# A change to a kernel

A Trainium2 kernel in raw Bass. Each change is traced through the code before it is run; then its result is given, and at the end why.

## The inputs

The reference program's inputs, by name, type and shape:

~~~text
L0_attn_x: float32 [2, 1024, 256]
L0_attn_Wqkv: float32 [256, 768]
L0_attn_Wproj: float32 [256, 256]
L0_attn_lambda_q1: float32 [8]
L0_attn_lambda_k1: float32 [8]
L0_attn_lambda_q2: float32 [8]
L0_attn_lambda_k2: float32 [8]
L0_ffn_w_router: float32 [256]
L0_ffn_wq: float32 [256, 2048]
L0_ffn_bq: float32 [2048]
L0_ffn_wk: float32 [256, 1024]
L0_ffn_bk: float32 [1024]
L0_ffn_wv: float32 [256, 1024]
L0_ffn_bv: float32 [1024]
L0_ffn_wo: float32 [2048, 256]
L0_ffn_w_gate: float32 [256, 1024]
L0_ffn_w_up: float32 [256, 1024]
L0_ffn_w_down: float32 [1024, 256]
L0_ffn_ln1_w: float32 [256]
L0_ffn_ln2_w: float32 [256]
L1_attn_memory: float32 [256, 128]
L1_attn_Wq: float32 [1024, 256]
L1_attn_Wk: float32 [1024, 128]
L1_attn_Wv: float32 [1024, 128]
L1_attn_Wo: float32 [256, 1024]
L1_attn_log_beta: float32 [8]
L1_attn_g_state: float32 [256]
L1_attn_b_state: float32 [256]
L1_attn_g_mem: float32 [128]
L1_attn_b_mem: float32 [128]
L1_ffn_W_fc: float32 [1024, 256]
L1_ffn_W_proj: float32 [256, 1024]
~~~

## The kernel

This version passes the check below. Parts that the changes do not touch are left out, as marked.

~~~python
from contextlib import ExitStack
import numpy as np
import concourse.bass as bass
from concourse import mybir
F32 = mybir.dt.float32
BF16 = mybir.dt.bfloat16
ALU = mybir.AluOpType
ACT = mybir.ActivationFunctionType
AX = mybir.AxisListType
ds = bass.ds
P = 128
B, T, D = 2, 1024, 256
NT = B * T // P
TB = T // P
KC = D // P
GT = 4
NG = NT // GT
LN_EPS = 1e-5
# ... lines 19 to 42 left out
def hold(eng, sem, value, passed):
    eng.wait_ge(sem, value)
    if not isinstance(value, int):
        eng.sem_inc(passed, 1)
class Semaphores:
    def __init__(self, nc, ctx, prefix=""):
        self.nc, self.ctx, self.prefix, self.made = nc, ctx, prefix, []
    def __call__(self, name):
        self.made.append(self.ctx.enter_context(self.nc.semaphore(self.prefix + name)))
        return self.made[-1]
    def clear(self):
        with self.nc.Block() as block:
            @block.gpsimd
            def _(pool):
                for s in self.made:
                    pool.sem_clear(s)
class Count:
    def __init__(self, eng, sem):
        self.eng, self.sem, self.n, self.base = eng, sem, 0, 0
    def step(self, ins):
        ins.then_inc(self.sem, 1)
        self.n += 1
        return ins
    def join(self):
        self.eng.wait_ge(self.sem, self.base + self.n)
    def link(self, ins):
        self.step(ins)
        self.join()
def attention_inputs(nc, K, w_qkv_in, x_in, lam_in):
    X, ident, qk_parts, VA = K.X, K.ident, K.qk_parts, K.VA
    with ExitStack() as ctx:
        sb = lambda n, s, d=F32: ctx.enter_context(nc.sbuf_tensor(n, s, d))
        sem = Semaphores(nc, ctx)
        w = sb("a0_w", [P, KC, 3 * D])
        xn = sb("a0_xn", [P, GT, D])
        xT = sb("a0_xT", [P, KC, GT * P])
        stats = sb("a0_stats", [P, NT, 6])
        mv = sb("a0_mv", [P, NT, 2])
        rstd = sb("a0_rstd", [P, NT])
        mhalf = K.mhalf
# ... lines 83 to 86 left out
        turned = ctx.enter_context(nc.psum_tensor("a0_turned", [P, KC, GT * P], F32))
# ... lines 88 to 90 left out
        s_ident, s_rstd, s_pool, s_dve, s_act = (sem("a0_s_ident"), sem("a0_s_rstd"), sem("a0_s_pool"),
                                                 sem("a0_s_dve"), sem("a0_s_act"))
        s_stat = sem("a0_s_stat")
        s_xn, s_turned, s_xT, s_qk, s_v = sem("a0_s_xn"), sem("a0_s_turned"), sem("a0_s_xT"), sem("a0_s_qk"), sem("a0_s_v")
# ... lines 95 to 97 left out
        block = ctx.enter_context(nc.Block())
# ... lines 99 to 106 left out
            def in_order(g):
                hold(sp, s_lo, 4 * g + 4, K.s_held)
                sp.dma_start(qk_parts.rearrange("j s c t -> c (j s) t")[:, :, ds(g * GT * P, GT * P)],
                             parts[:].rearrange("p j s t -> p (j s) t")).then_inc(s_parts, 16)
                hold(sp, s_parts, 16 * g + 16, K.s_held)
# ... lines 112 to 136 left out
            def in_order(g):
                for j in range(4):
                    hold(pool, s_rest, 4 * g + j + 1, K.s_held)
                    pool.tensor_copy(parts[:, j, 1, :], rest[:, j, :]).then_inc(s_mid, 1)
# ... lines 141 to 147 left out
        def _(dve):
# ... lines 149 to 167 left out
            def normal(g):
                dve.wait_ge(s_turned, g)
                for k in range(GT):
                    dve.tensor_scalar(xn[:, k, :], X[:, ds(g * GT + k, 1), :], mv[:, ds(g * GT + k, 1), 0],
                                      rstd[:, ds(g * GT + k, 1)], ALU.subtract, ALU.mult).then_inc(s_xn, 1)
# ... lines 173 to 191 left out
        def _(act):
            act.wait_ge(s_lame, 1)
            act.activation(lam_s[:, 2:4], lam_s[:, 0:2], ACT.Exp).then_inc(s_lame, 1)
            def in_order(g):
                act.wait_ge(s_turned, g + 1)
                act.wait_ge(s_v, g)
                act.activation(xT[:], turned[:], ACT.Copy).then_inc(s_xT, 1)
                act.wait_ge(s_parts, 16 * g)
                for j in range(4):
                    act.wait_ge(s_qk, 4 * g + j + 1)
                    act.activation(parts[:, j, 0, :], qk_ps[:, j, :], ACT.Copy).then_inc(s_hi, 1)
            in_order(0)
            with act.Fori(1, NG) as g:
                in_order(g)
# ... lines 206 to 232 left out
def attention_heads(nc, K):
# ... lines 234 to 238 left out
    with ExitStack() as ctx:
        sb = lambda n, s, d=F32: ctx.enter_context(nc.sbuf_tensor("a1_" + n, s, d))
        ps = lambda n, s, d=F32: ctx.enter_context(nc.psum_tensor("a1_" + n, s, d))
        sem = Semaphores(nc, ctx, "a1_")
# ... lines 243 to 253 left out
        sq, ms, r = sb("sq", [P, NT, VD0]), sb("ms", [P, NT]), K.rms
        nat, sc, OT, misc = ps("nat", [P, 2, 512]), ps("sc", [P, 3, 512]), ps("OT", [P, T]), ps("misc", [P, 512])
        W, G = K.W_raw, 2 * NWG // H0
# ... lines 257 to 266 left out
        block = ctx.enter_context(nc.Block())
# ... lines 268 to 314 left out
        def _(pool):
# ... lines 316 to 319 left out
            def outputs(h):
# ... lines 321 to 334 left out
            def ternary(h):
# ... lines 336 to 339 left out
                link = lambda ins: (e.step(ins), hold(pool, s_tern, e.base + e.n, K.s_held))
# ... lines 341 to 357 left out
            def period(h):
                if h.next(1).exists():
                    values_of(h.next(1))
                for n in DIAG_CHUNKS:
# ... lines 362 to 364 left out
                    col, last = 0, None
                    for kt, q0, w in PROB_CHUNKS[n]:
                        if q0 == kt * P:
                            v = PT[:, n % 3, :, col:col + P]
                            last = pool.affine_select(out=v, in_=v, compare_op=ALU.is_ge, fill=0.0, base=0,
# ... lines 370 to 386 left out
        def _(dve):
            dve.memset(mpart[:], NEG).then_inc(s_mdve, 1)
            dve.wait_ge(s_mdve, 1)
            def unit_maxima(h, u):
# ... lines 391 to 395 left out
                src = nat[:, u % 2, 0:cnt * w].rearrange("p (a w) -> p a w", a=cnt)
# ... lines 397 to 401 left out
            def split(h):
# ... lines 403 to 416 left out
            def outputs(h):
                dve.wait_ge(s_ons, h.count(2, 2))
                dve.wait_ge(s_tn, h.count(1, 1))
                dve.reciprocal(rec[:], ONS[:, :, :, VD0]).then_inc(s_rec, 1)
                dve.wait_ge(s_rec, h.count(2, 1))
                dve.tensor_scalar(rec[:, :, 2:4], rec[:, :, 2:4], K.neglam[:, 0:1], None, ALU.mult).then_inc(s_rec, 1)
            def squares(h):
                dve.wait_ge(s_sq, h.count(1, 1))
                dve.tensor_reduce(ms[:], sq[:], AX.X, ALU.add).then_inc(s_sum, 1)
                dve.wait_ge(s_sum, h.count(1, 1))
                c = (1.0 - LAMBDA_INIT) ** -2
                dve.tensor_scalar(r[:, :, ds(h.n, 1)].rearrange("p t a -> p (t a)"), ms[:], c / VD0, c * LN_EPS, ALU.mult,
                                  ALU.add).then_inc(s_ms, 1)
            def period(h):
                first, second = h.next(1), h.next(2)
# ... lines 432 to 458 left out
        def _(act):
# ... lines 460 to 467 left out
            def period(h):
                last = h.next(-1)
# ... lines 470 to 489 left out
        def _(pe):
# ... lines 491 to 510 left out
            def maxima(h):
                first, second = h.next(1), h.next(2)
# ... lines 513 to 564 left out
            def period(h):
                last, between = h.next(-1), maxima(h)
# ... lines 567 to 587 left out
            last = Head(0, H0 - 1)
# ... lines 589 to 592 left out
def add_normalised(nc, ctx, K, name, semaphore):
    sb = lambda n, s, d=F32: ctx.enter_context(nc.sbuf_tensor(f"{name}_{n}", s, d))
    sem = lambda n: semaphore(f"{name}_{n}")
    stats, mv, rstd, ys = sb("stats", [P, GT, 6]), sb("mv", [P, GT, 2]), sb("rstd", [P, GT]), sb("ys", [P, GT, D])
    s_stat, s_mv, s_var, s_rstd, s_ys, s_add = (sem("s_stat"), sem("s_mv"), sem("s_var"), sem("s_rstd"), sem("s_ys"),
                                                sem("s_add"))
    class Tail:
        added = s_add
        scaled = s_ys
        def vector(self, dve, y_ps, g, between=None):
            for k in range(GT):
                dve.bn_stats(stats[:, k, :], y_ps[:, k, :]).then_inc(s_stat, 1)
            hold(dve, s_stat, GT * g + GT, K.s_held)
            for k in range(GT):
                dve.bn_aggr(mv[:, k, :], stats[:, k, :]).then_inc(s_mv, 1)
# ... lines 608 to 610 left out
            dve.wait_ge(s_add, g)
            for k in range(GT):
                dve.tensor_scalar(ys[:, k, :], y_ps[:, k, :], mv[:, k, 0:1], rstd[:, k:k + 1], ALU.subtract,
                                  ALU.mult).then_inc(s_ys, 1)
        def gpsimd(self, pool, g):
            hold(pool, s_mv, GT * g + GT, K.s_held)
            hold(pool, s_ys, GT * g, K.s_held)
            pool.tensor_scalar(rstd[:], mv[:, :, 1], LN_EPS, None, ALU.add).then_inc(s_var, 1)
            pool.wait_ge(s_var, g + 1)
            pool.tensor_tensor(rstd[:], rstd[:], K.mhalf[:, 0:GT], ALU.pow).then_inc(s_rstd, 1)
            pool.wait_ge(s_ys, GT * g + GT)
            x = K.X[:, ds(g * GT, GT), :]
            pool.tensor_tensor(x, x, ys[:], ALU.add).then_inc(s_add, 1)
    return Tail()
def attention_output(nc, K):
    DIFF = K.DIFF
    with ExitStack() as ctx:
        sb = lambda n, s, d=F32: ctx.enter_context(nc.sbuf_tensor(n, s, d))
        sem = Semaphores(nc, ctx)
        r = K.rms
        dn = sb("a2_dn", [P, GT, D])
        dT = sb("a2_dT", [P, KC, GT * P])
# ... lines 633 to 644 stand in the diff
            def scaled(g):
                dve.wait_ge(s_turned, g)
                for k in range(GT):
                    dve.tensor_tensor(dn[:, k, :].rearrange("p (h d) -> p h d", h=H0),
                                      DIFF[:, ds(g * GT + k, 1), :, :].rearrange("p t h d -> p (t h) d"),
                                      r[:, ds(g * GT + k, 1), :].rearrange("p t (h a) -> p (t h) a", a=1)
                                      .broadcast_to([P, H0, VD0]), ALU.mult).then_inc(s_dn, 1)
            def in_order(g, last=False):
                if not last:
                    scaled(g + 1)
                dve.wait_ge(s_y, g + 1)
                tail.vector(dve, y_ps, g)
            scaled(0)
            in_order(0)
            with dve.Fori(1, NG - 1) as g:
                in_order(g)
            in_order(NG - 1, last=True)
        @block.gpsimd
        def _(pool):
            def in_order(g):
                tail.gpsimd(pool, g)
            in_order(0)
            with pool.Fori(1, NG) as g:
# ... lines 668 to 680 stand in the diff
                pe.wait_ge(s_dn, GT * g + GT)
                pe.wait_ge(s_dT, g)
                for k in range(GT):
                    for m in range(KC):
                        ins = pe.transpose(turned[:, m, k * P:(k + 1) * P], dn[:, k, m * P:(m + 1) * P], K.ident[:])
                ins.then_inc(s_turned, 1)
            def in_order(g, last=False):
                pe.wait_ge(s_dT, g + 1)
                pe.wait_ge(tail.scaled, GT * g)
                for k in range(GT):
                    for m in range(KC):
                        ins = pe.matmul(y_ps[:, k, :], dT[:, m, k * P:(k + 1) * P], K.w_proj[:, m, :],
                                        start=(m == 0), stop=(m == KC - 1))
# ... lines 694 to 704 stand in the diff
    K.lam_in, K.neglam = sb("lam_in", [P, 4, HD0]), sb("neglam", [P, 1])
    K.QS, K.KS = sb("QS", [P, 3, 2, B * T], BF16), sb("KS", [P, 3, 2, B * T], BF16)
    K.rms = sb("rms", [P, NT, H0])
    K.W_raw = sb("W_raw", [P, 2 * NWG, WG])
    K.s_ffn = ctx.enter_context(nc.semaphore("s_ffn"))
    K.qk_parts = nc.dram_tensor("qk_parts", [4, 3, P, B * T], BF16, kind="Internal").ap()
TOPK = T // 8
S = B * TOPK
# ... lines 713 to 721 left out
def route(nc, K, w):
    HS, ET, SEL = K.HS, K.ET, K.SEL
    with ExitStack() as ctx:
        sb = lambda n, s, d=F32: ctx.enter_context(nc.sbuf_tensor(n, s, d))
        ps = lambda n, s, d=F32: ctx.enter_context(nc.psum_tensor(n, s, d))
        sem = Semaphores(nc, ctx)
        stats, mv, rstd = sb("b0_stats", [P, NT, 6]), sb("b0_mv", [P, NT, 2]), sb("b0_rstd", [P, NT])
# ... lines 729 to 735 left out
        before = sb("b0_before", [P, P])
# ... lines 737 to 744 left out
        (s_st, s_mv, s_rstd, s_hs, s_sc, s_spr, s_srow, s_hit, s_tot, s_sel, s_rank, s_rc, s_e, s_et, s_etc, s_g, s_gc, s_pool,
         s_cst) = (
            sem("b0_" + n) for n in "st mv rstd hs sc spr srow hit tot sel rank rc e et etc g gc pool cst".split())
        brow, s_brow, s_bt = sb("b0_brow", [H1 + KV1, 2, HD1]), sem("b0_brow_s"), sem("b0_bt")
        ctx.callback(sem.clear)
        block = ctx.enter_context(nc.Block())
        @block.sync
        def _(sp):
            load_routed(sp, K, w, ROUTED_LOADS[:1])
            hh = HD1 // 2
            for r0, n, src in ((0, H1, w["bq"]), (H1, KV1, w["bk"])):
                rows = src.rearrange("(h d) -> h d", d=HD1)
                sp.dma_start(brow[r0:r0 + n, 0, :], rows).then_inc(s_brow, 16)
                sp.dma_start(brow[r0:r0 + n, 1, 0:hh], rows[:, hh:HD1]).then_inc(s_brow, 16)
                sp.dma_start(brow[r0:r0 + n, 1, hh:HD1], rows[:, 0:hh]).then_inc(s_brow, 16)
            load_routed(sp, K, w, ROUTED_LOADS[1:])
# ... lines 761 to 835 left out
        def _(act):
            act.wait_ge(s_bt, 1)
            for k, dst in enumerate((K.b_qk, K.b_qk_sw)):
                act.activation(dst[:], r_ps[:, 128 * (k + 1):128 * (k + 1) + H1 + KV1], ACT.Copy).then_inc(s_bt, 1)
            for q in range(4):
                act.wait_ge(s_et, q + 1)
                act.activation(ET[:, 4 * q:4 * q + 4, :], et_ps[:, 4 * q:4 * q + 4, :], ACT.Copy).then_inc(s_etc, 1)
# ... lines 843 to 881 left out
def routed_ffn(nc, K):
    XS, ROPE = K.XS, K.ROPE
    NQ = H1 + KV1
    with ExitStack() as ctx:
        sb = lambda n, s, d=F32: ctx.enter_context(nc.sbuf_tensor(n, s, d))
        ps = lambda n, s, d=F32: ctx.enter_context(nc.psum_tensor(n, s, d))
        sem = Semaphores(nc, ctx)
        sq = sb("b1_sq", [P, B, D])
        rs = sb("b1_rs", [P, B])
        h = sb("b1_h", [P, B, D])
        hT = sb("b1_hT", [P, KC, S])
# ... lines 893 to 907 left out
        y_ps = ps("b1_y", [P, B, D])
# ... lines 909 to 912 left out
        block = ctx.enter_context(nc.Block())
# ... lines 914 to 949 left out
        def _(dve):
# ... lines 951 to 965 left out
            def outputs(g):
                dve.wait_ge(s_o, g + 1)
                dve.tensor_copy(aT[:, 2 * g:2 * g + 2, :].rearrange("p h s -> p (h s)"), o_ps[:]).then_inc(s_oc, 1)
# ... lines 969 to 1042 left out
        def _(pe):
            turn_h(pe, 0)
            pe.wait_ge(s_hT, 1)
            for u in range(NQ):
                if u in (0, H1):
                    pe.wait_ge(K.s_loaded["w_q" if u == 0 else "w_k"], 16)
                W = K.w_q if u < H1 else K.w_k
# ... lines 1050 to 1081 left out
            def turn(g):
                pe.wait_ge(s_pn, g + 1)
                if g >= 1:
                    pe.wait_ge(s_ptc, g)
                for e in range(2):
                    for n in range(3):
                        ins = pe.transpose(t_ps[:, e, n * P:(n + 1) * P], prob[:, g % 2, e, n * P:(n + 1) * P],
                                           K.ident[:])
                ins.then_inc(s_pt, 1)
# ... lines 1091 to 1137 left out
def routed_output(nc, K):
    with ExitStack() as ctx:
        sem = Semaphores(nc, ctx)
        y_ps = ctx.enter_context(nc.psum_tensor("b2_y", [P, 2, GT, D], F32))
        out = ctx.enter_context(nc.sbuf_tensor("b2_out", [P, GT, D], F32))
        s_y, s_o = sem("b2_y_"), sem("b2_o_")
        tail = add_normalised(nc, ctx, K, "b2t", sem)
        ctx.callback(sem.clear)
        block = ctx.enter_context(nc.Block())
        @block.tensor
        def _(pe):
            for g in range(NG):
                if g >= 2:
                    pe.wait_ge(s_o, GT * (g - 1))
                for k in range(GT):
                    t = g * GT + k
                    ins = pe.matmul(y_ps[:, g % 2, k, :], K.ET[:, t, :], K.GX[:, t // TB, :], start=True, stop=True)
                ins.then_inc(s_y, 1)
        @block.vector
        def _(dve):
            for g in range(NG):
                dve.wait_ge(s_y, g + 1)
                dve.wait_ge(tail.scaled, GT * g)
                for k in range(GT):
                    t = g * GT + k
                    dve.scalar_tensor_tensor(out=out[:, k, :], in0=K.HS[:, t, :], scalar=K.NSEL[:, t:t + 1],
                                             in1=y_ps[:, g % 2, k, :], op0=ALU.mult, op1=ALU.add).then_inc(s_o, 1)
                dve.wait_ge(s_o, GT * g + GT)
                tail.vector(dve, out, g)
        @block.gpsimd
        def _(pool):
            for g in range(NG):
                tail.gpsimd(pool, g)
# ... lines 1171 to 1180 left out
    sb = lambda n, s, d=F32: ctx.enter_context(nc.sbuf_tensor(n, s, d))
    K.w_q, K.w_k, K.w_v = sb("w_q", [P, KC, H1 * HD1]), sb("w_k", [P, KC, KV1 * HD1]), sb("w_v", [P, KC, KV1 * HD1])
    K.w_o = sb("w_o", [P, H1 * HD1 // P, D])
    K.w_gate, K.w_up, K.w_down = sb("w_gate", [P, KC, FF1]), sb("w_up", [P, KC, FF1]), sb("w_down", [P, FF1 // P, D])
    K.w_router, K.ln1, K.ln2, K.b_v = sb("w_router", [P, D]), sb("ln1", [P, D]), sb("ln2", [P, D]), sb("b_v", [P, KV1 * HD1])
    K.rope_tab = sb("rope_tab", [P, TB, 2 * HD1])
    K.routed = dict(w_router=K.w_router, ln1=K.ln1, rope_tab=K.rope_tab, w_q=K.w_q, w_k=K.w_k, b_v=K.b_v, w_v=K.w_v, w_o=K.w_o,
                    ln2=K.ln2, w_gate=K.w_gate, w_up=K.w_up, w_down=K.w_down)
    K.s_loaded = {n: ctx.enter_context(nc.semaphore("loaded_" + n)) for n in ROUTED_LOADS}
    K.b_qk, K.b_qk_sw = sb("b_qk", [P, H1 + KV1]), sb("b_qk_sw", [P, H1 + KV1])
    K.HS, K.ET = sb("HS", [P, NT, D]), sb("ET", [P, NT, P])
    K.SCORE, K.SEL, K.NSEL = sb("SCORE", [P, NT]), sb("SEL", [P, NT]), sb("NSEL", [P, NT])
    K.XS, K.GX, K.ROPE = sb("XS", [P, B, D + 1]), sb("GX", [P, B, D]), sb("ROPE", [P, 2, S])
STEPS, H2, HD2, NMEM, MD = 3, 8, 128, 256, 128
MC = NMEM // P
ROUNDS = 3
def memory_products(nc, K, w):
    with ExitStack() as ctx:
        sb = lambda n, s, d=F32: ctx.enter_context(nc.sbuf_tensor("c0_" + n, s, d))
        sem = Semaphores(nc, ctx, "c0_")
        mem, WkT, WvT, WoT, Wq = K.memory, K.WkT, K.WvT, K.WoT, K.Wq
        stats, mv, rstd, mn, mnT = (sb("stats", [P, MC, 6]), sb("mv", [P, MC, 2]), sb("rstd", [P, MC]),
# ... lines 1203 to 1210 left out
        s_st, s_pool, s_rs, s_mn, s_T, s_mT, s_kv, s_kvc, s_pr, s_prc, s_beta, s_trs, s_t = (
            sem(n) for n in "st pool rs mn T mT kv kvc pr prc beta trs t".split())
        ctx.callback(sem.clear)
        block = ctx.enter_context(nc.Block())
        @block.sync
        def _(sp):
            load_memory(sp, K, w)
# ... lines 1218 to 1296 left out
def memory_attention(nc, K):
    NR = ROUNDS
    UNITS = len(UNIT_TILES)
# ... lines 1300 to 1303 left out
    SCORE_BANKS, TURN_BANKS = 3, 2
    LAST = NR + 2
    tile_of, step_of, unit_at, before = UNIT_TILES, [], {}, []
# ... lines 1307 to 1312 left out
    outputs, output_end, k, n, p = {}, [], 0, 0, 0
# ... lines 1314 to 1330 left out
    with ExitStack() as ctx:
        sb = lambda n, s, d=F32: ctx.enter_context(nc.sbuf_tensor("c1_" + n, s, d))
        ps = lambda n, s: ctx.enter_context(nc.psum_tensor("c1_" + n, s, F32))
        sem = Semaphores(nc, ctx, "c1_")
        xs, hT, ys = sb("xs", [P, 2, D]), sb("hT", [P, 2, KC, P]), sb("ys", [P, 2, D])
# ... lines 1336 to 1341 left out
        ystat, ymv, yr, ynm = sb("ystat", [P, 2, 6]), sb("ymv", [P, 2, 2]), sb("yr", [P, 2]), sb("ynm", [P, 2])
        z_ps, T_ps, y_ps, h_ps = ps("z", [P, SCORE_BANKS, 512]), ps("T", [P, TURN_BANKS, 512]), ps("y", [P, 2, 512]), ps("h", [P, 512])
        s_ra, s_rp = [sem(f"ra{r}") for r in range(NR + 1)], [sem(f"rp{r}") for r in range(NR + 1)]
        (s_z, s_zc, s_max, s_first, s_tau0, s_stat, s_chain, s_tau, s_T, s_w, s_xs, s_hps, s_hT, s_y, s_yst, s_yp, s_yr, s_ys,
         s_add) = (sem(n) for n in "z zc max first tau0 stat chain tau T w xs hps hT y yst yp yr ys add".split())
        ctx.callback(sem.clear)
        block = ctx.enter_context(nc.Block())
        def split(i, h):
            return R[:, slot(i), h // 2, :].rearrange("p (n e) -> p n e", e=2)[:, :, h % 2]
# ... lines 1351 to 1361 left out
        def wait_slot(eng, i):
            if step_of[i] == 0 and slot_of[tile_of[i]][1] is not None:
                eng.wait_ge(s_y, finish.index(slot_of[tile_of[i]][1]) + 1)
# ... lines 1365 to 1367 left out
            else:
                eng.wait_ge(s_ra[r], by_act(i, r) + act_heads(i, r).index(h) + 1)
        @block.sync
# ... lines 1371 to 1377 stand in the diff
                tile, step = tile_of[i], step_of[i]
                if step == 0:
                    pe.wait_ge(s_hT, KC * (tile + 1))
                for b in banks:
# ... lines 1382 to 1386 left out
                    for e in range(2):
                        h = 2 * b + e
                        for m in range(2):
                            L, G = (hT[:, tile % 2, m, :], K.M) if step == 0 else (weights(i, h, m), K.G)
                            ins = pe.matmul(z_ps[:, n % SCORE_BANKS, e * NMEM:(e + 1) * NMEM], L, G[:, m, h, :], start=(m == 0), stop=(m == 1))
                    ins.then_inc(s_z, 1)
            def transposes(i, banks):
                for b in banks:
# ... lines 1395 to 1403 left out
                    ins.then_inc(s_T, 1)
            def products(some):
                for k, n in some:
                    i = unit_at[finish[k], STEPS - 1]
                    if n == 0:
                        pe.wait_ge(s_w, 4 * i + 4)
                        if k >= 2:
                            pe.wait_ge(s_ys, k - 1)
                    h, m = divmod(n, MC)
                    ins = pe.matmul(y_ps[:, k % 2, 0:D], weights(i, h, m), K.VO[:, m, h, :], start=(n == 0), stop=(n == 15))
                    if n == 15:
                        ins.then_inc(s_y, 1)
            def turn(tile):
                pe.wait_ge(s_xs, tile + 1)
                if tile >= 1:
                    pe.wait_ge(s_hT, KC * tile)
                for m in range(KC):
                    ins = pe.transpose(h_ps[:, m * P:(m + 1) * P], xs[:, tile % 2, m * P:(m + 1) * P], K.ident[:])
                ins.then_inc(s_hps, 1)
# ... lines 1423 to 1436 left out
        def _(act):
# ... lines 1438 to 1445 left out
            def squares(i):
                for b in range(4):
                    n = 4 * i + b
                    act.wait_ge(s_T, n + 1)
                    act.activation(R[:, slot(i), b, :], T_ps[:, n % TURN_BANKS, :], ACT.Square).then_inc(s_w, 1)
# ... lines 1451 to 1512 left out
        def _(dve):
# ... lines 1514 to 1560 left out
            def next_thresholds(p):
# ... lines 1562 to 1584 left out
                if p - LAST >= 0:
                    last = min(p - LAST, UNITS - 1)
# ... lines 1587 to 1591 left out
            for p in range(FIRST, END):
                first = first_threshold(p - 1) if exists(p - 1) else iter(())
                for r in range(NR):
# ... lines 1595 to 1597 left out
                    if r == 0 and p - 1 in output_end:
                        k = output_end.index(p - 1)
                        dve.wait_ge(s_y, k + 1)
                        dve.bn_stats(ystat[:, k % 2, :], y_ps[:, k % 2, 0:D]).then_inc(s_yst, 1)
                    if r == 1 and p - 1 in output_end:
                        k = output_end.index(p - 1)
                        dve.wait_ge(s_yst, 2 * k + 1)
                        if k >= 2:
                            dve.wait_ge(s_yr, k - 1)
                        dve.bn_aggr(ymv[:, k % 2, :], ystat[:, k % 2, :]).then_inc(s_yst, 1)
                    if r == 1 and p - 2 in output_end:
                        k = output_end.index(p - 2)
                        dve.wait_ge(s_ys, k + 1)
                        dve.tensor_tensor(K.X[:, finish[k], :], K.X[:, finish[k], :], ys[:, k % 2, :], ALU.add).then_inc(s_add, 1)
                    if r == 1 and p + 2 in begin:
# ... lines 1613 to 1615 left out
                        dve.tensor_scalar(xs[:, tile % 2, :], K.X[:, tile, :], K.x_mean[:, tile:tile + 1],
                                          K.x_rstd[:, tile:tile + 1], ALU.subtract, ALU.mult).then_inc(s_xs, 1)
# ... lines 1618 to 1620 left out
                if exists(p):
                    for n, _ in enumerate(largest(p)):
# ... lines 1623 to 1627 left out
UNIT_TILES = (0, 1, 2, 3, 4, 5, 0, 1, 2, 3, 6, 7, 5, 0, 2, 1, 6, 7, 3, 4, 5, 8, 6, 9, 10, 4, 11, 7, 12, 8, 9, 13, 14, 10, 11, 15, 12, 9,
              13, 14, 11, 15, 10, 8, 13, 12, 14, 15)
ROOT_SLOPE, ROOT_AT_0 = 0.5 * 8.0 ** -0.5, 0.5 * 8.0 ** 0.5
# ... lines 1631 to 1637 stand in the diff
def alloc_memory_inputs(nc, ctx, K):
    sb = lambda n, s, d=F32: ctx.enter_context(nc.sbuf_tensor(n, s, d))
    K.memory, K.WkT, K.WvT = sb("memory", [P, MC, MD]), sb("WkT", [P, H2 * HD2]), sb("WvT", [P, H2 * HD2])
    K.WoT, K.Wq = sb("WoT", [P, H2, D]), sb("Wq", [P, H2, D])
    K.g_mem, K.b_mem, K.beta = sb("g_mem", [P, 1]), sb("b_mem", [P, 1]), sb("beta", [P, H2])
    K.s_mem = ctx.enter_context(nc.semaphore("s_mem"))
def load_memory(sp, K, w):
    row = lambda a, n_: a.rearrange("(a n) -> a n", a=1).broadcast_to([P, n_])
    col = lambda a, m=0: a.rearrange("(p a) -> p a", a=1)[m * P:(m + 1) * P, :]
    K.MEM_LOADS = 0
    for dst, src in ((K.memory[:], w["memory"].rearrange("(c p) d -> p c d", p=P)), (K.g_mem[:], col(w["g_mem"])),
# ... lines 1649 to 1651 left out
                     *((dst[:, m:m + 1], col(w[n], m)) for dst, n in ((K.g_state, "g_state"), (K.b_state, "b_state"))
                       for m in range(KC))):
        sp.dma_start(dst, src).then_inc(K.s_mem, 16)
        K.MEM_LOADS += 1
FF3, WG = 1024, 64
HC = FF3 // P
NWG = D * FF3 // P // WG
# ... lines 1659 to 1860 stand in the diff
                     w[name].rearrange("(c p) n -> p c n", p=P)).then_inc(K.s_ffn, 16)
class Shared:
    pass
def sandwich(nc, w, out):
    K = Shared()
    with ExitStack() as ctx:
        sb = lambda n, s, d=F32: ctx.enter_context(nc.sbuf_tensor(n, s, d))
        K.X, K.ident, K.ident_bf, K.mask = (sb("X", [P, NT, D]), sb("ident", [P, P]), sb("ident_bf", [P, P], BF16),
                                            sb("mask", [P, P], BF16))
# ... lines 1870 to 1876 stand in the diff
            alloc_attention(nc, stage, K)
            K.w_proj_in = w["L0_attn_Wproj"]
            attention_inputs(nc, K, w["L0_attn_Wqkv"], w["L0_attn_x"], [w["L0_attn_lambda_" + n] for n in ("q1", "k1", "q2", "k2")])
            attention_heads(nc, K)
            attention_output(nc, K)
        with ExitStack() as stage:
            alloc_routed(nc, stage, K)
# ... lines 1884 to 1887 left out
        with ExitStack() as stage:
            alloc_memory(nc, stage, K)
            with ExitStack() as inputs:
                alloc_memory_inputs(nc, inputs, K)
# ... lines 1892 to 1899 stand in the diff
    from concourse.bass_utils import run_bass_kernel_spmd
    layouts = dict(inputs)
    for n in ("Wk", "Wv", "Wo"):
        layouts[f"L1_attn_{n}T"] = np.asarray(layouts.pop("L1_attn_" + n)).T
# ... lines 1904 to 1914 left out
~~~

## The check

Each version is built for the chip and then run in the instruction-level simulator with its race detector on. The run must end, and the outputs must be finite and agree with the reference within bounds. A version can fail by a data race, a semaphore race, a deadlock, NaN or inf, wrong values, a read of memory that it has not written, or a refusal by the build. The simulator fills memory that was never written with NaN and refuses most reads of bytes that still belong to an earlier tile. The race detector takes semaphore waits and drains, with what follows from them, as order. Queue order serves between TensorE's matmuls and transposes, except in the row-tile case below; on another engine it does not order a compute instruction's write after an earlier compute instruction's read, whatever the distance. It also counts as data races, when nothing orders them, two engines on one PSUM bank and 32-partition quadrant, reads included; two matmuls from different row tiles of one tiling mode into one bank and quadrant; and two Pool instructions in which different Q7 cores both read or both write the same 16 partitions, the cores being counted from each operand's start partition. A wait on an engine's compute instruction covers its earlier compute instructions. Most reads of SBUF or PSUM bytes last written under another tensor's name are refused, padding included.

## Change 1, to the kernel above

~~~diff
--- before.py
+++ after.py
@@ -633,12 +633,18 @@
         turned = ctx.enter_context(nc.psum_tensor("a2_turned", [P, KC, GT * P], F32))
         y_ps = ctx.enter_context(nc.psum_tensor("a2_y", [P, GT, D], F32))
         s_dn, s_turned, s_dT, s_y = sem("a2_dn_"), sem("a2_turned_"), sem("a2_dT_"), sem("a2_y_")
+        s_wT, s_wc = sem("a2_wT_"), sem("a2_wc_")
+        W_T = sb("a2_W_T", [P, 2, 2 * HC * P])
+        w_ps = ctx.enter_context(nc.psum_tensor("a2_w", [P, 4, 512], F32))
+        W1T, W2T = W_T[:, 0].rearrange("p (m f) -> p m f", m=KC), W_T[:, 1].rearrange("p (u d) -> p u d", u=HC)
+        BLOCKS = ((0, 1, 2), (3, 4, 5), (6, 7), ())
         tail = add_normalised(nc, ctx, K, "a2t", sem)
         ctx.callback(sem.clear)
         block = ctx.enter_context(nc.Block())
         @block.sync
         def _(sp):
-            sp.dma_start(K.ternary, K.W_raw[:]).then_inc(K.s_ternary, 16)
+            sp.wait_ge(s_wc, 8)
+            sp.dma_start(K.ternary, W_T[:]).then_inc(K.s_ternary, 16)
             sp.wait_ge(K.s_ternary, 16)
         @block.vector
         def _(dve):
@@ -668,13 +674,18 @@
                 in_order(g)
         @block.scalar
         def _(act):
-            def in_order(g):
+            def copy_d(g):
                 act.wait_ge(s_turned, g + 1)
                 act.wait_ge(s_y, g)
                 act.activation(dT[:], turned[:], ACT.Copy).then_inc(s_dT, 1)
-            in_order(0)
-            with act.Fori(1, NG) as g:
-                in_order(g)
+            copy_d(0)
+            for g in range(NG):
+                if g + 1 < NG:
+                    copy_d(g + 1)
+                for q in BLOCKS[g]:
+                    act.wait_ge(s_wT, q + 1)
+                    dst = W1T[:, :, q * 256:(q + 1) * 256] if q < 4 else W2T[:, 2 * (q - 4):2 * (q - 4) + 2, :]
+                    act.activation(dst, w_ps[:, q % 4, :].rearrange("p (m r) -> p m r", m=2), ACT.Copy).then_inc(s_wc, 1)
         @block.tensor
         def _(pe):
             def turn(g):
@@ -694,11 +705,22 @@
                 ins.then_inc(s_y, 1)
                 if not last:
                     turn(g + 1)
+            w1 = K.W_raw[:, 0:NWG, :].rearrange("p (c g) k -> p c (g k)", c=HC)
+            w2 = K.W_raw[:, NWG:2 * NWG, :].rearrange("p (c g) k -> p c (g k)", c=KC)
+            def turn_weights(q):
+                if q >= 4:
+                    pe.wait_ge(s_wc, q - 3)
+                for a in range(2):
+                    for b in range(2):
+                        src = (w1[:, 2 * q + b, a * P:(a + 1) * P] if q < 4 else
+                               w2[:, b, (2 * (q - 4) + a) * P:(2 * (q - 4) + a + 1) * P])
+                        ins = pe.transpose(w_ps[:, q % 4, (2 * a + b) * P:(2 * a + b + 1) * P], src, K.ident[:])
+                ins.then_inc(s_wT, 1)
             turn(0)
-            in_order(0)
-            with pe.Fori(1, NG - 1) as g:
-                in_order(g)
-            in_order(NG - 1, last=True)
+            for g in range(NG):
+                in_order(g, last=(g == NG - 1))
+                for q in BLOCKS[g]:
+                    turn_weights(q)
 def alloc_attention(nc, ctx, K):
     sb = lambda n, s, d=F32: ctx.enter_context(nc.sbuf_tensor(n, s, d))
     K.VA, K.w_proj, K.DIFF = sb("VA", [P, NT, H0, 2 * VD0]), sb("w_proj", [P, KC, D]), sb("DIFF", [P, NT, H0, VD0])
@@ -1371,7 +1393,7 @@
         def _(sp):
             sp.wait_ge(s_z, 4 * (begin[-1] + 1))
             sp.wait_ge(K.s_ternary, 16)
-            sp.dma_start(K.W_nat[:].rearrange("p n g k -> p (n g) k"), K.ternary).then_inc(K.s_ternary, 16)
+            sp.dma_start(K.W_T[:], K.ternary).then_inc(K.s_ternary, 16)
         @block.tensor
         def _(pe):
             def scores(i, banks):
@@ -1631,7 +1653,7 @@
 RELAX = 0.4
 def alloc_memory(nc, ctx, K):
     sb = lambda n, s, d=F32: ctx.enter_context(nc.sbuf_tensor(n, s, d))
-    K.M = K.W_nat[:].rearrange("p n g k -> p (n g k)").rearrange("p (m h n) -> p m h n", m=2, h=H2)
+    K.M = K.W_T[:].rearrange("p m (h n) -> p m h n", h=H2)
     K.G, K.VO = sb("mem_G", [P, 2, H2, NMEM]), sb("mem_VO", [P, 2, H2, D])
     K.g_state, K.b_state = sb("g_state", [P, KC]), sb("b_state", [P, KC])
     K.x_mean, K.x_rstd = sb("x_mean", [P, NT]), sb("x_rstd", [P, NT])
@@ -1659,202 +1681,199 @@
 RMS3_EPS = float(np.finfo(np.float32).eps)
 THRESHOLD = 0.5 + 2.0 ** -9
 TERN_STEPS = 16
-def turned_weights(nc, K):
-    with ExitStack() as ctx:
-        sb = lambda n, s, d=F32: ctx.enter_context(nc.sbuf_tensor("d0_" + n, s, d))
-        sem = Semaphores(nc, ctx, "d0_")
-        W = K.W_nat
-        stats, mv, rstd = sb("stats", [P, NT, 6]), K.ffn_mv, K.ffn_rstd
-        turned = ctx.enter_context(nc.psum_tensor("d0_turned", [P, 8, 512], F32))
-        s_T, s_c, s_st, s_pool = (sem(n) for n in "T c st pool".split())
-        ctx.callback(sem.clear)
-        block = ctx.enter_context(nc.Block())
-        @block.scalar
-        def _(act):
-            for q in range(8):
-                act.wait_ge(s_T, q + 1)
-                if q < 4:
-                    act.activation(K.W1T[:, :, q * 256:(q + 1) * 256], turned[:, q, :].rearrange("p (m r) -> p m r", m=KC),
-                                   ACT.Copy).then_inc(s_c, 1)
-                else:
-                    act.activation(K.W2T[:, 2 * (q - 4):2 * (q - 4) + 2, :], turned[:, q, :].rearrange("p (u r) -> p u r", u=2),
-                                   ACT.Copy).then_inc(s_c, 1)
-        @block.gpsimd
-        def _(pool):
-            c = Count(pool, s_pool)
-            pool.wait_ge(s_st, 2 * NT)
-            c.link(pool.tensor_scalar(rstd[:], mv[:, :, 1], LN_EPS, None, ALU.add))
-            c.link(pool.tensor_tensor(rstd[:], rstd[:], K.mhalf[:], ALU.pow))
-        @block.vector
-        def _(dve):
-            for t in range(NT):
-                dve.bn_stats(stats[:, t, :], K.X[:, t, :]).then_inc(s_st, 1)
-            dve.wait_ge(s_st, NT)
-            for t in range(NT):
-                dve.bn_aggr(mv[:, t, :], stats[:, t, :]).then_inc(s_st, 1)
-        @block.tensor
-        def _(pe):
-            pe.wait_ge(K.s_ternary, 32)
-            w1 = W[:, 0].rearrange("p (c g) k -> p c (g k)", c=HC)
-            w2 = W[:, 1].rearrange("p (c g) k -> p c (g k)", c=KC)
-            for q in range(4):
-                for m in range(KC):
-                    for r in range(2):
-                        ins = pe.transpose(turned[:, q, (2 * m + r) * P:(2 * m + r + 1) * P], w1[:, 2 * q + r, m * P:(m + 1) * P],
-                                           K.ident[:])
-                ins.then_inc(s_T, 1)
-            for q in range(4):
-                for u in range(2):
-                    for m in range(KC):
-                        ins = pe.transpose(turned[:, 4 + q, (2 * u + m) * P:(2 * u + m + 1) * P],
-                                           w2[:, m, (2 * q + u) * P:(2 * q + u + 1) * P], K.ident[:])
-                ins.then_inc(s_T, 1)
 def ternary_ffn(nc, K, out):
+    H2BUFS = 4
     with ExitStack() as ctx:
         sb = lambda n, s, d=F32: ctx.enter_context(nc.sbuf_tensor("d1_" + n, s, d))
         sem = Semaphores(nc, ctx, "d1_")
         ps = lambda n, s: ctx.enter_context(nc.psum_tensor("d1_" + n, s, F32))
-        mv, rstd = K.ffn_mv, K.ffn_rstd
+        xstat, xmv, xr = sb("xstat", [P, GT, 6]), sb("xmv", [P, GT, 2]), sb("xr", [P, GT])
         xn, xT = sb("xn", [P, GT, D]), sb("xT", [P, KC, GT * P])
-        r, hT, h2, acc = sb("r", [P, 2, 512]), sb("hT", [P, HC, 512]), sb("h2", [P, 2, 512]), sb("acc", [P, 512])
-        ones, rs, y = sb("ones", [P, 1]), sb("rs", [P, GT]), sb("y", [P, GT, D])
+        hT, h2, acc = sb("hT", [P, HC, 512]), sb("h2", [P, H2BUFS, 512]), sb("acc", [P, 512])
+        ystat, ymv, yr, ys = sb("ystat", [P, GT, 6]), sb("ymv", [P, GT, 2]), sb("yr", [P, GT]), sb("ys", [P, GT, D])
+        ones = sb("ones", [P, 1])
         turned, h_ps, y_ps, ms_ps = ps("turned", [P, KC, 512]), ps("h", [P, 3, 512]), ps("y_", [P, GT, D]), ps("ms", [P, 512])
-        s_xn, s_T, s_xT, s_h, s_r, s_sq, s_h2, s_acc, s_y, s_ms, s_rs, s_ysc, s_out, s_cst = (
-            sem(n) for n in "xn T xT h r sq h2 acc y ms rs ysc out cst".split())
-        tail = add_normalised(nc, ctx, K, "d1t", sem)
+        (s_cst, s_xst, s_xmv, s_xv, s_xr, s_xn, s_T, s_xT, s_h, s_sq, s_h2, s_acc, s_y, s_ms, s_yst, s_ymv, s_yv, s_yc, s_yr,
+         s_ys, s_add, s_out) = (sem(n) for n in "cst xst xmv xv xr xn T xT h sq h2 acc y ms yst ymv yv yc yr ys add out".split())
         block = ctx.enter_context(nc.Block())
+        LAST = NG - 1
+        factors = lambda g: ((0, GT),) if g < LAST else ((0, GT - 1), (GT - 1, GT))
         @block.sync
         def _(sp):
             rows = out.rearrange("b (t p) d -> p (b t) d", p=P)
-            def in_order(g):
-                hold(sp, tail.added, g + 1, K.s_held)
-                sp.dma_start(rows[:, ds(g * GT, GT), :], K.X[:, ds(g * GT, GT), :]).then_inc(s_out, 16)
-            in_order(0)
-            with sp.Fori(1, NG) as g:
-                in_order(g)
-            sp.wait_ge(s_out, 16 * NG)
+            for g in range(NG):
+                for n, (a, b) in enumerate(factors(g)):
+                    sp.wait_ge(s_add, g + n + 1)
+                    sp.dma_start(rows[:, g * GT + a:g * GT + b, :], K.X[:, g * GT + a:g * GT + b, :]).then_inc(s_out, 16)
+            sp.wait_ge(s_out, 16 * (NG + 1))
         @block.gpsimd
         def _(pool):
+            def x_root(g):
+                pool.wait_ge(s_xmv, GT * g + GT)
+                pool.wait_ge(s_xn, GT * g)
+                pool.tensor_scalar(xr[:], xmv[:, :, 1], LN_EPS, None, ALU.add).then_inc(s_xv, 1)
+                pool.wait_ge(s_xv, g + 1)
+                pool.tensor_tensor(xr[:], xr[:], K.mhalf[:, 0:GT], ALU.pow).then_inc(s_xr, 1)
+            def y_root(g, n):
+                a, b = factors(g)[n]
+                pool.wait_ge(s_yv, g + n + 1)
+                pool.tensor_scalar(yr[:, a:b], yr[:, a:b], LN_EPS * RMS3_EPS, None, ALU.add).then_inc(s_yc, 1)
+                pool.wait_ge(s_yc, g + n + 1)
+                pool.tensor_tensor(yr[:, a:b], yr[:, a:b], K.mhalf[:, a:b], ALU.pow).then_inc(s_yr, 1)
+            def add(g, a, b):
+                pool.wait_ge(s_ys, GT * g + b)
+                x = K.X[:, g * GT + a:g * GT + b, :]
+                pool.tensor_tensor(x, x, ys[:, a:b, :], ALU.add).then_inc(s_add, 1)
             pool.memset(ones[:], 1.0).then_inc(s_cst, 1)
-            def in_order(g):
+            x_root(0)
+            x_root(1)
+            for g in range(NG):
+                if g > 0:
+                    y_root(g - 1, 0)
                 for u in range(1, HC):
                     pool.wait_ge(s_h2, HC * g + u + 1)
                     if u >= 2:
                         pool.wait_ge(s_acc, (HC - 1) * g + u - 1)
-                    pool.tensor_tensor(acc[:], acc[:], h2[:, u % 2, :], ALU.add).then_inc(s_acc, 1)
-                pool.wait_ge(s_rs, 2 * g + 1)
-                pool.tensor_tensor(rs[:], rs[:], K.mhalf[:, 0:GT], ALU.pow).then_inc(s_rs, 1)
-                tail.gpsimd(pool, g)
-            in_order(0)
-            with pool.Fori(1, NG) as g:
-                in_order(g)
+                    pool.tensor_tensor(acc[:], acc[:], h2[:, u % H2BUFS, :], ALU.add).then_inc(s_acc, 1)
+                    if g > 0 and u == 3:
+                        add(g - 1, 0, GT)
+                if g + 2 < NG:
+                    x_root(g + 2)
+            y_root(LAST, 0)
+            y_root(LAST, 1)
+            add(LAST, 0, GT - 1)
         @block.vector
         def _(dve):
-            def normal(g):
-                dve.wait_ge(s_T, g)
+            def row_stats(g):
                 for k in range(GT):
-                    dve.tensor_scalar(xn[:, k, :], K.X[:, ds(g * GT + k, 1), :], mv[:, ds(g * GT + k, 1), 0],
-                                      rstd[:, ds(g * GT + k, 1)], ALU.subtract, ALU.mult).then_inc(s_xn, 1)
-            def squares(g):
-                dve.wait_ge(s_y, g)
+                    dve.bn_stats(xstat[:, k, :], K.X[:, g * GT + k, :]).then_inc(s_xst, 1)
+                dve.wait_ge(s_xst, GT * g + GT)
+                for k in range(GT):
+                    dve.bn_aggr(xmv[:, k, :], xstat[:, k, :]).then_inc(s_xmv, 1)
+            def normal(g, k):
+                if k == 0:
+                    dve.wait_ge(s_xr, g + 1)
+                    dve.wait_ge(s_T, g)
+                dve.tensor_scalar(xn[:, k, :], K.X[:, g * GT + k, :], xmv[:, k, 0:1], xr[:, k:k + 1], ALU.subtract,
+                                  ALU.mult).then_inc(s_xn, 1)
+            def square(g, u):
+                dve.wait_ge(s_h, HC * g + u + 1)
+                if u == 0:
+                    dve.wait_ge(s_y, GT * g)
+                dve.scalar_tensor_tensor(hT[:, u, :], h_ps[:, u % 3, :], 0.0, h_ps[:, u % 3, :], ALU.max,
+                                         ALU.mult).then_inc(s_sq, 1)
+            def y_stats(g, a, b):
+                for k in range(a, b):
+                    dve.wait_ge(s_y, GT * g + k + 1)
+                    dve.bn_stats(ystat[:, k, :], y_ps[:, k, :]).then_inc(s_yst, 1)
+                dve.wait_ge(s_yst, GT * g + b)
+                for k in range(a, b):
+                    dve.bn_aggr(ymv[:, k, :], ystat[:, k, :]).then_inc(s_ymv, 1)
+            def factor(g, n):
+                a, b = factors(g)[n]
+                dve.wait_ge(s_ms, g + 1)
+                dve.wait_ge(s_ymv, GT * g + b)
+                dve.scalar_tensor_tensor(yr[:, a:b], ms_ps[:, a:b], LN_EPS / FF3, ymv[:, a:b, 1], ALU.mult,
+                                         ALU.add).then_inc(s_yv, 1)
+            def scaled(g, n, a, b):
+                dve.wait_ge(s_yr, g + n + 1)
+                dve.wait_ge(s_add, g)
+                for k in range(a, b):
+                    dve.tensor_scalar(ys[:, k, :], y_ps[:, k, :], ymv[:, k, 0:1], yr[:, k:k + 1], ALU.subtract,
+                                      ALU.mult).then_inc(s_ys, 1)
+            row_stats(0)
+            for k in range(GT):
+                normal(0, k)
+            row_stats(1)
+            for g in range(NG):
                 for u in range(HC):
-                    dve.wait_ge(s_r, HC * g + u + 1)
-                    dve.tensor_tensor(hT[:, u, :], r[:, u % 2, :], r[:, u % 2, :], ALU.mult).then_inc(s_sq, 1)
-            def outputs(g):
-                dve.wait_ge(s_y, g + 1)
-                dve.wait_ge(s_ms, g + 1)
-                dve.tensor_scalar(rs[:], ms_ps[:, 0:GT], 1.0 / FF3, RMS3_EPS, ALU.mult, ALU.add).then_inc(s_rs, 1)
-                dve.wait_ge(s_rs, 2 * g + 2)
-                dve.wait_ge(tail.scaled, GT * g)
-                for k in range(GT):
-                    dve.tensor_scalar(y[:, k, :], y_ps[:, k, :], rs[:, k:k + 1], None, ALU.mult).then_inc(s_ysc, 1)
-                dve.wait_ge(s_ysc, GT * g + GT)
-                tail.vector(dve, y, g)
-            normal(0)
-            def in_order(g):
-                normal(g + 1)
-                squares(g)
-                outputs(g)
-            in_order(0)
-            with dve.Fori(1, NG - 1) as g:
-                in_order(g)
-            squares(NG - 1)
-            outputs(NG - 1)
+                    square(g, u)
+                    if g == 0 and u < GT:
+                        normal(1, u)
+                    if g > 0 and u == 0:
+                        factor(g - 1, 0)
+                    if g > 0 and u == 2:
+                        scaled(g - 1, 0, 0, 2)
+                    if g > 0 and u == 3:
+                        scaled(g - 1, 0, 2, 4)
+                if g + 2 < NG:
+                    row_stats(g + 2)
+                if g < LAST:
+                    y_stats(g, 0, 2)
+                if g + 2 < NG:
+                    for k in range(GT):
+                        normal(g + 2, k)
+                if g < LAST:
+                    y_stats(g, 2, GT)
+            for n, (a, b) in enumerate(factors(LAST)):
+                y_stats(LAST, a, b)
+                factor(LAST, n)
+                if n == 0:
+                    scaled(LAST, 0, a, b)
+            scaled(LAST, 1, GT - 1, GT)
+            dve.wait_ge(s_ys, GT * NG)
+            dve.wait_ge(s_add, NG)
+            x = K.X[:, NT - 1, :]
+            dve.tensor_tensor(x, x, ys[:, GT - 1, :], ALU.add).then_inc(s_add, 1)
         @block.scalar
         def _(act):
             def copy_x(g):
                 act.wait_ge(s_T, g + 1)
                 act.wait_ge(s_h, HC * g)
                 act.activation(xT[:], turned[:], ACT.Copy).then_inc(s_xT, 1)
-            def hidden(g):
+            copy_x(0)
+            for g in range(NG):
                 act.wait_ge(s_ms, g)
-                for u in range(HC + 1):
-                    if u < HC:
-                        act.wait_ge(s_h, HC * g + u + 1)
-                        if u >= 2:
-                            act.wait_ge(s_sq, HC * g + u - 1)
-                        act.activation(r[:, u % 2, :], h_ps[:, u % 3, :], ACT.Relu).then_inc(s_r, 1)
-                    if u >= 1:
-                        n = u - 1
-                        act.wait_ge(s_sq, HC * g + n + 1)
-                        if n >= 3:
-                            act.wait_ge(s_acc, (HC - 1) * g + n - 2)
-                        act.activation(h2[:, n % 2, :] if n else acc[:], hT[:, n, :], ACT.Square).then_inc(s_h2, 1)
-            copy_x(0)
-            def in_order(g):
-                hidden(g)
-                copy_x(g + 1)
-            in_order(0)
-            with act.Fori(1, NG - 1) as g:
-                in_order(g)
-            hidden(NG - 1)
+                for n in range(HC):
+                    act.wait_ge(s_sq, HC * g + n + 1)
+                    if n > H2BUFS:
+                        act.wait_ge(s_acc, (HC - 1) * g + n - H2BUFS)
+                    act.activation(h2[:, n % H2BUFS, :] if n else acc[:], hT[:, n, :], ACT.Square).then_inc(s_h2, 1)
+                if g < LAST:
+                    copy_x(g + 1)
         @block.tensor
         def _(pe):
             def turn(g):
-                pe.wait_ge(s_xn, GT * g + GT)
                 pe.wait_ge(s_xT, g)
                 for k in range(GT):
+                    pe.wait_ge(s_xn, GT * g + k + 1)
                     for m in range(KC):
                         ins = pe.transpose(turned[:, m, k * P:(k + 1) * P], xn[:, k, m * P:(m + 1) * P], K.ident[:])
                 ins.then_inc(s_T, 1)
             def first(g):
                 pe.wait_ge(s_xT, g + 1)
                 for u in range(HC):
-                    pe.wait_ge(s_r, HC * g + max(u - 2, 0))
+                    pe.wait_ge(s_sq, HC * g + max(u - 2, 0))
                     for m in range(KC):
                         ins = pe.matmul(h_ps[:, u % 3, :], K.W1T[:, m, u * P:(u + 1) * P], xT[:, m, :], start=(m == 0),
                                         stop=(m == KC - 1))
                     ins.then_inc(s_h, 1)
             def second(g):
-                pe.wait_ge(s_ysc, GT * g)
-                pe.wait_ge(s_sq, HC * g + HC)
+                pe.wait_ge(s_ys, GT * g)
                 for k in range(GT):
                     for u in range(HC):
+                        if k == 0:
+                            pe.wait_ge(s_sq, HC * g + u + 1)
                         ins = pe.matmul(y_ps[:, k, :], hT[:, u, k * P:(k + 1) * P], K.W2T[:, u, :], start=(u == 0),
                                         stop=(u == HC - 1))
-                ins.then_inc(s_y, 1)
-                pe.wait_ge(s_acc, (HC - 1) * (g + 1))
-                pe.wait_ge(s_rs, 2 * g)
-                for k in range(GT):
-                    ins = pe.matmul(ms_ps[:, k:k + 1], acc[:, k * P:(k + 1) * P], ones[:], start=True, stop=True)
-                ins.then_inc(s_ms, 1)
+                    ins.then_inc(s_y, 1)
+                    if k == 1:
+                        pe.wait_ge(s_acc, (HC - 1) * (g + 1))
+                        pe.wait_ge(s_yv, g)
+                        for n in range(GT):
+                            ins = pe.matmul(ms_ps[:, n:n + 1], acc[:, n * P:(n + 1) * P], ones[:], start=True, stop=True)
+                        ins.then_inc(s_ms, 1)
             pe.wait_ge(s_cst, 1)
+            pe.wait_ge(K.s_ternary, 32)
             turn(0)
-            def in_order(g):
+            for g in range(NG):
                 first(g)
-                turn(g + 1)
+                if g < LAST:
+                    turn(g + 1)
                 second(g)
-            in_order(0)
-            with pe.Fori(1, NG - 1) as g:
-                in_order(g)
-            first(NG - 1)
-            second(NG - 1)
-def alloc_ffn(nc, ctx, K):
-    sb = lambda n, s, d=F32: ctx.enter_context(nc.sbuf_tensor(n, s, d))
-    K.W1T, K.W2T = sb("W1T", [P, KC, FF3]), sb("W2T", [P, HC, D])
-    K.ffn_mv, K.ffn_rstd = sb("ffn_mv", [P, NT, 2]), sb("ffn_rstd", [P, NT])
 def alloc_ffn_inputs(nc, ctx, K):
-    K.W_nat = ctx.enter_context(nc.sbuf_tensor("W_nat", [P, 2, NWG, WG], F32))
+    K.W_T = ctx.enter_context(nc.sbuf_tensor("W_T", [P, 2, 2 * HC * P], F32))
+    K.W1T, K.W2T = K.W_T[:, 0].rearrange("p (m f) -> p m f", m=KC), K.W_T[:, 1].rearrange("p (u d) -> p u d", u=HC)
 def load_ffn(sp, K, w):
     for n, (name, c) in enumerate((("W_fc", HC), ("W_proj", KC))):
         sp.dma_start(K.W_raw[:, n * NWG:(n + 1) * NWG, :].rearrange("p (c g) k -> p c (g k)", c=c),
@@ -1870,7 +1889,7 @@
         K.mhalf = sb("mhalf", [P, NT])
         K.s_held = ctx.enter_context(nc.semaphore("s_held"))
         K.s_ternary = ctx.enter_context(nc.semaphore("s_ternary"))
-        K.ternary = nc.dram_tensor("ternary", [P, 2 * NWG, WG], F32, kind="Internal").ap()
+        K.ternary = nc.dram_tensor("ternary", [P, 2, 2 * HC * P], F32, kind="Internal").ap()
         part = lambda prefix: {n[len(prefix):]: a for n, a in w.items() if n.startswith(prefix)}
         K.w_memory, K.w_ffn = part("L1_attn_"), part("L1_ffn_")
         with ExitStack() as stage:
@@ -1892,8 +1911,6 @@
                 memory_products(nc, K, K.w_memory)
             memory_attention(nc, K)
         with ExitStack() as stage:
-            alloc_ffn(nc, stage, K)
-            turned_weights(nc, K)
             ternary_ffn(nc, K, out)
 def kernel(**inputs):
     import concourse.bacc as bacc
~~~

### Trace

1. The diff, hunk by hunk.
 - `attention_output` setup: adds `s_wT`, `s_wc`, SBUF `W_T` [128, 2, 2048] F32 and PSUM `w_ps` (4 banks). The sync queue waits `s_wc` 8 and stores `W_T`.
 - ACT and PE of that block: loops are unrolled, and weight transposes q = 0..7 and their copies are added.
 - `memory_attention`: the load now goes to `K.W_T`.
 - `alloc_memory`: `K.M` is a view of `K.W_T`.
 - `turned_weights` and `alloc_ffn` are removed. `ternary_ffn` gets new statistics, roots, a new square into `hT`, a 4-deep `h2`, and new `s_y` counts.
 - `alloc_ffn_inputs` and the DRAM tensor `ternary` are reshaped, and the two calls are removed.

2. Attention output, space and shapes. `turned` takes 2 banks, `y_ps` 2 and `w_ps` 4: 8 banks in all. `W_T` is 2·2048·4 = 16384 B per partition, and the full SBUF total cannot be formed. NWG is 32, so `w1` is [128, 8, 256] and `w2` is [128, 2, 1024]. For q = 1, a = 1, b = 0 the source is `w1[:, 2, 128:256]` and the output columns are 256:384. The copy puts it in `W1T[:, 1, 256:384]`, which is block f = 2 of m = 1. For q = 5, a = u and b = m give `W2T[:, 2 + u, m*P...]`. Both match the removed transposes.

3. Can the PE/ACT interleave lock up? PE: y(0), turn(1), weights 0,1,2; y(1), turn(2), weights 3,4,5; y(2), turn(3), weights 6,7. ACT: d(0), d(1), copies 0,1,2, d(2), copies 3,4,5, d(3), copies 6,7. Block q = 4 reuses bank 0 after `s_wc` 1, q = 5 after 2, q = 6 after 3 and q = 7 after 4; each of those copies precedes, on ACT, anything that depends on the waiting PE instruction. PE in y(1) waits `s_dT` 2, given by d(1), which needs only `s_turned` 2 and `s_y` 1. No cycle exists.

4. Who writes the weight bytes before they are read? `sp.wait_ge(s_wc, 8)` covers all eight copies before the store, and `sp.wait_ge(K.s_ternary, 16)` holds the block open. In memory attention the load waits for the step-0 scores through `s_z`, which are the readers of `K.M`. In the last stage PE waits `K.s_ternary` 32 before reading `W1T`, under the name `W_T`. This closes.

5. `ternary_ffn` names and banks. There are 22 semaphore names on each side. PSUM: `turned` 2 banks, `h_ps` 3, `y_ps` [128, 4, 256] 2, `ms_ps` 1: 8. A slice `y_ps[:, k, :]` is 1024 B, so k = 0,1 share one bank and k = 2,3 the next.

6. Input statistics. Does `row_stats(1)` overwrite `xstat` under `bn_aggr(0)`? `normal(0, 0)` waits `s_xr` 1, and Pool reached that only after `s_xmv` 4, so the aggregates are done. Does `bn_aggr` of group 1 overwrite `xmv` under `normal(0)`? The wait `s_xst` 8 is on later DVE instructions and covers the earlier ones. `xr` is rewritten by Pool after `s_xn` 4. For group 2 the numbers are `s_xst` 12, `s_xmv` 12, `s_xn` 8 and `s_T` 2; the same chain holds.

7. Squares. `h_ps` slot u % 3 is rewritten after `s_sq` 8g + u - 2. For u = 3 that is 8g + 1, the square of u = 0. `hT` is rewritten after `s_y` 4g, and after ACT's reads: the new hidden block needs `s_xT` g + 1, and `copy_x` follows those ACT reads with its increment. `h2` slot 1 is reused at n = 5 after `s_acc` 7g + 1. These close.

8. Operands of the new square: `dve.scalar_tensor_tensor(hT[:, u, :], h_ps[:, u % 3, :], 0.0, h_ps[:, u % 3, :], ...)`. Both tensor inputs are PSUM. The Trainium skill's PSUM page allows a VectorE instruction at most one PSUM tensor input; given two, the chip reads the second as zeros and reports no error. On the chip `hT` would be zero. Whether the build refuses it or the simulator models it is not stated, so this is a fault of uncertain form (refusal or wrong values).

9. Output, PE side, g = 0. `second(0)` does eight matmuls into `y_ps[:, 0, :]`, then `ins.then_inc(s_y, 1)`, so `s_y` is 1. It goes straight on to k = 1: the added `s_sq` wait applies only for `k == 0`. The eight matmuls of k = 1 write columns 256:512 of the same bank, and then `s_y` is 2.

10. Output, DVE side, g = 0. `y_stats(0, 0, 2)` executes `dve.wait_ge(s_y, GT * g + k + 1)`, which is 1 for k = 0, then `dve.bn_stats(ystat[:, 0, :], y_ps[:, 0, :])`. Does anything order this read against the k = 1 matmuls? Before it DVE waits on `s_h`, `s_sq` producers and `s_xst`, none raised by k = 1. PE waits on nothing of DVE's `s_yst` before k = 1, and `s_ys` is 0 there. The two accesses touch one bank and all four quadrants, and no semaphore stands between them.

11. Does that pair count although the columns differ? The check counts two engines on one bank and quadrant, reads included. The Trainium skill's PSUM page likewise says to guard by bank and quadrant, since disjoint columns still collide. For k = 2 the read after `s_y` 3 meets the k = 3 matmuls in the next bank. A middle trip repeats it at `s_y` 5 and 6. In the last group `y_stats(3, 0, 3)` reads k = 2 after `s_y` 15 while k = 3 is written. In the removed code a single increment after all k prevented this.

12. Remaining places. `factor` has one PSUM input, `ms_ps`; `ms_ps` is rewritten after `s_yv` g. The formula of `factor` and `y_root` together, var + LN_EPS·(sum/FF3 + RMS3_EPS), equals the two former normalisations folded together. `ys` is rewritten after `s_add` g, `yr` after the scaled instructions covered by `s_yst`. The last group's counts are `s_yv` 4 and 5, `s_yr` 4 and 5, `s_add` 4 by Pool and 5 by DVE, which first waits `s_add` 4. The output waits 16·5 for five stores. No deadlock appears: Pool's `y_root(0, 0)` needs `factor(0, 0)` after `square(1, 0)`, which needs nothing from that Pool step.

13. Weighing. The attention-output part closes. In `ternary_ffn` the `bn_stats` read of `y_ps[:, 0, :]` is unordered with the k = 1 matmuls in the same bank on every schedule, and the check states that pair as a data race. The double PSUM input would come earlier only if the build refuses it, which nothing printed establishes; as wrong values it would show after the race. The forecast is a data race by PSUM bank conflict, with a build refusal as the main alternative.

Verdict before the run: it fails with a data race (chance of passing: 7 in 100).

### Result

The version was refused by the build.

~~~text
AssertionError: scalar_tensor_tensor: in0 and in1 cannot both be in PSUM; an instruction reads at most one non-scalar input from PSUM (copy one to SBUF first)
  line 1914, in sandwich: ternary_ffn(nc, K, out)
  line 1745, in ternary_ffn: @block.vector
  line 1790, in _: square(g, u)
  line 1763, in square: dve.scalar_tensor_tensor(hT[:, u, :], h_ps[:, u % 3, :], 0.0, h_ps[:, u % 3, :], ALU.max,
~~~

## Trying a fix

Step 8: the refused `in0` and `in1` at line 1763 are both `h_ps[:, u % 3, :]`. A repair needs an SBUF operand: DVE puts the relu in `hT`, then squares it there. Steps 9 to 11's bank race, still unseen, needs `y_stats` to await each bank's last slice.

~~~diff
--- before.py
+++ after.py
@@ -1696,4 +1696,5 @@
         (s_cst, s_xst, s_xmv, s_xv, s_xr, s_xn, s_T, s_xT, s_h, s_sq, s_h2, s_acc, s_y, s_ms, s_yst, s_ymv, s_yv, s_yc, s_yr,
          s_ys, s_add, s_out) = (sem(n) for n in "cst xst xmv xv xr xn T xT h sq h2 acc y ms yst ymv yv yc yr ys add out".split())
+        s_r = sem("r")
         block = ctx.enter_context(nc.Block())
         LAST = NG - 1
@@ -1761,9 +1762,10 @@
                 if u == 0:
                     dve.wait_ge(s_y, GT * g)
-                dve.scalar_tensor_tensor(hT[:, u, :], h_ps[:, u % 3, :], 0.0, h_ps[:, u % 3, :], ALU.max,
-                                         ALU.mult).then_inc(s_sq, 1)
+                dve.tensor_scalar(hT[:, u, :], h_ps[:, u % 3, :], 0.0, None, ALU.max).then_inc(s_r, 1)
+                dve.wait_ge(s_r, HC * g + u + 1)
+                dve.tensor_tensor(hT[:, u, :], hT[:, u, :], hT[:, u, :], ALU.mult).then_inc(s_sq, 1)
             def y_stats(g, a, b):
                 for k in range(a, b):
-                    dve.wait_ge(s_y, GT * g + k + 1)
+                    dve.wait_ge(s_y, GT * g + k - k % 2 + 2)
                     dve.bn_stats(ystat[:, k, :], y_ps[:, k, :]).then_inc(s_yst, 1)
                 dve.wait_ge(s_yst, GT * g + b)
~~~

Each DVE instruction now has at most one PSUM tensor input. `s_r` orders the in-place square after the relu, and `s_sq` still releases `h_ps` and `hT` only after both. The `s_y` waits become 4g + 2 and 4g + 4, so no read shares a bank with running matmuls; PE needs no later DVE step to reach them. No SBUF is added, one semaphore is. The unrun scalar and tensor blocks remain the main risk. Chance of passing: 82 in 100.

The patched version passed the check.

The run confirms that the version builds and passes the simulated check, not run on a chip. The patch cures the fault: one PSUM input remains, in the relu. It gives up the one-instruction square, and in each bank the overlap of one slice's `bn_stats` with the next slice's matmuls; in the last group the statistics of k = 2, in the first part of the split, now wait for k = 3 as well. No run tested the `s_y` hunk alone, so the race is unproven.

## Why change 1 failed

A VectorE instruction takes at most one tensor input from PSUM, and a slice used twice counts as two. The builder enforces it, and the Trainium skill's PSUM page gives the same limit. Before the change ACT wrote the Relu into the SBUF tensor `r`, and DVE multiplied `r` by itself, so neither input of the square was in PSUM.

On a chip. The build refuses this version, so no program exists and nothing reaches a chip.

The trace in hindsight. Step 8 quoted the faulty line and the right rule, then left its form open. Step 13 went wrong: it ranked a race first because "nothing printed establishes" a refusal. The check lists "a refusal by the build" among its failures, and each version is built before it is simulated. An illegal operand that the build refuses, fixed in the instruction whatever the schedule, should have outranked any race.

The bank conflict of steps 9 to 11 never came to a run. The code supports it: nothing orders the `bn_stats` read of k = 0 against the k = 1 matmuls in the same bank. The patched version does not have it, since `k - k % 2 + 2` waits for both slices of a bank. Step 11 is loose on its middle trip: of its two counts only `s_y` 5 leaves a read that can meet the k = 1 matmuls, because `s_y` 6 marks them finished. Step 10 lists the DVE waits wrongly: DVE waits on no `s_sq`, and it also waits on `s_xr` and `s_T`. The k = 1 matmuls raise none of these, so its conclusion holds.

To carry over. When a change feeds a VectorE instruction straight from PSUM in place of an SBUF copy, count its PSUM tensor inputs, the same slice used twice counting as two. Rank an operand that breaks this rule ahead of any race, because the build comes before the run.
